# A change to a kernel

A Trainium2 kernel in Tile for eight cores. Each change is traced through the code before it is run; then its result is given, and at the end why.

## The inputs

From the reference program:

~~~python
kernel_name = 'mk_adaln_d1_jaxref_r4_7e2388'
~~~

The reference program's inputs, by name, type and shape, before any split over the cores:

~~~text
L0_attn_query: bfloat16 [4, 2048, 256]
L0_attn_Wq: bfloat16 [256, 256]
L0_attn_Wk: bfloat16 [256, 256]
L0_attn_Wv: bfloat16 [256, 256]
L0_attn_Wo: bfloat16 [256, 256]
L0_attn_lambda_q1: bfloat16 [8]
L0_attn_lambda_k1: bfloat16 [8]
L0_attn_lambda_q2: bfloat16 [8]
L0_attn_lambda_k2: bfloat16 [8]
L0_attn_subln_w: bfloat16 [16]
L0_ffn_weight: bfloat16 [256, 256]
L0_c: bfloat16 [4, 256]
L0_wmod: bfloat16 [256, 1536]
~~~

## The kernel

This version passes the check below. Parts that the changes do not touch are left out, as marked.

~~~python
# ... lines 1 to 3 stand in the diff
from concourse.libnrt import PhysicalAddress, get_dma_mask_from_physical, logical_to_physical_core_id
from concourse.masks import make_identity
F32 = mybir.dt.float32
BF16 = mybir.dt.bfloat16
I16 = mybir.dt.int16
AF = mybir.ActivationFunctionType
ALU = mybir.AluOpType
AX = mybir.AxisListType
LAMBDA_INIT = float(0.8 - 0.6 * np.exp(-0.3 * 12))
EPS = 1e-5
QSCALE = float(8 ** -0.5 * 128.0 * np.log2(np.e))
# ... lines 15 to 23 left out
def kernel(tc, ins, outs):
    nc = tc.nc
    out = outs[0]
    xq = ins["L0_attn_query"]
    pid = nc.partition_id()
    half = pid % 2
    with (
        tc.tile_pool(name="const", bufs=1) as cp,
# ... lines 32 to 40 stand in the diff
        wmod_v = ins["L0_wmod"][:, :].rearrange("(o p) f -> p o f", p=128)
        cT = cp.tile([128, 2], BF16, name="cT")
        lamv = cp.tile([128, 4, 8], BF16, name="lamv")
        subrow = cp.tile([128, 16], BF16, name="subrow")
        def load_x(hx, j):
            src_off = half * 1024 if hx == 0 else (1 - half) * 1024
            xv = xq[0, bass.ds(src_off, 1024), :].rearrange("(p t) e -> p t e", p=128)
            nc.sync.dma_start(out=x_t[hx][:, 4 * j:4 * j + 4, :], in_=xv[:, 4 * j:4 * j + 4, :])
        def load_w(name, eng):
            t = cp.tile([128, 2, 256], BF16, name="n_" + name)
            eng.dma_start(out=t[:], in_=ins[name][:, :].rearrange("(o p) e -> p o e", p=128))
            return t
# ... lines 53 to 62 stand in the diff
        for j, nm in enumerate(("q1", "k1", "q2", "k2")):
            nc.sync.dma_start(out=lamv[:, j, :],
                              in_=ins["L0_attn_lambda_" + nm][:].partition_broadcast(128))
        nc.sync.dma_start(out=subrow[:], in_=ins["L0_attn_subln_w"][:].partition_broadcast(128))
        nc.sync.dma_start(out=wmod[:, :, 512:1536], in_=wmod_v[:, :, 512:1536])
        wo_n = load_w("L0_attn_Wo", nc.sync)
        wf_n = load_w("L0_ffn_weight", nc.sync)
        ident = cp.tile([128, 128], BF16, name="ident")
        epsb = cp.tile([128, 1], F32, name="epsb")
        nc.gpsimd.memset(epsb[:], EPS)
        make_identity(nc, ident[:])
        mask4 = cp.tile([128, 4], F32, name="mask4")
        v_t = [cp.tile([128, 4, 16, 32], BF16, name=f"v{sc}") for sc in range(4)]
        v0_t = [cp.tile([128, 4, 16, 32], BF16, name=f"w{sc}") for sc in range(4)]
        ones = cp.tile([128, 128], F32, name="ones")
        def v_pads(sc):
            for vt, one in ((v_t[sc], 1.0), (v0_t[sc], C0)):
                nc.gpsimd.memset(vt[:].bitcast(F32)[:, :, :, 8:16], 0.0)
                nc.gpsimd.memset(vt[:, :, :, 16:17], one)
        mod = cp.tile([128, 12], F32, name="mod")
        opc = cp.tile([128, 4], F32, name="opc")
        silu = cp.tile([128, 2], BF16, name="silu")
        kT = [cp.tile([128, 2, 512], BF16, name=f"kT{sc}") for sc in range(4)]
        qm = [cp.tile([128, 2, 4, 512], BF16, name=f"qm{t}") for t in range(2)]
# ... lines 87 to 99 stand in the diff
                                     rhs=silu[:, o:o + 1], start=(o == 0), stop=(o == 1))
            nc.vector.tensor_copy(mod[:, j0:j1], pmod[:, j0:j1])
        def transpose_w(src, pt):
            for o in range(2):
                for e in range(2):
                    nc.tensor.transpose(pt[:, 256 * e + 128 * o:256 * e + 128 * o + 128],
                                        src[:, o, 128 * e:128 * e + 128], ident[:])
        def bn(sc, ts):
            if sc not in lnb:
                lnb[sc] = wp.tile([128, 4, 2], F32, name="mv")
            for t in ts:
                st = wp.tile([128, 6], F32, name="st")
                nc.vector.bn_stats(out=st[:], in_=x_t[sc // 2][:, (sc % 2) * 4 + t, :])
                nc.vector.bn_aggr(out=lnb[sc][:, t, :], in_=st[:])
        def ln_scal(mv):
            rs = wp.tile([128, 4], F32, name="rs")
            rstd_of(rs[:], mv[:, :, 1], 1.0)
            nmr = wp.tile([128, 4], F32, name="nmr")
            nc.vector.scalar_tensor_tensor(out=nmr[:], in0=mv[:, :, 0], scalar=-1.0, in1=rs[:],
                                           op0=ALU.mult, op1=ALU.mult)
            return rs, nmr
        def ln_norm(sc, engs):
            rs, nmr = ln_scal(lnb.pop(sc))
            xh = wp.tile([128, 4, 256], BF16, name="xh")
            for t in range(4):
                engs[t].tensor_scalar(out=xh[:, t, :], in0=x_t[sc // 2][:, (sc % 2) * 4 + t, :],
# ... lines 126 to 139 stand in the diff
                                     scale=opc[:, k + e:k + e + 1])
            else:
                nc.vector.tensor_scalar(out=dst, in0=px, scalar1=opc[:, k + e:k + e + 1],
                                        scalar2=mod[:, 3 * k + e:3 * k + e + 1], op0=ALU.mult, op1=ALU.add)
        def proj(dst, w, sc, f):
            for e in range(2):
                nc.tensor.matmul(dst, lhsT=w[:, 256 * e + 128 * f:256 * e + 128 * f + 128], rhs=xTs[sc][:, e, :],
                                 start=(e == 0), stop=(e == 1))
        def v_mm(pv, sc, tp):
            for t in range(2):
                for e in range(2):
                    nc.tensor.matmul(pv[:, 256 * t:256 * t + 256],
                                     lhsT=xTs[sc][:, e, 128 * (2 * tp + t):128 * (2 * tp + t) + 128],
                                     rhs=wvT[:, 256 * e:256 * e + 256], start=(e == 0), stop=(e == 1))
            return v_t[sc][:, 2 * tp:2 * tp + 2, :, 0:16], pv[:].rearrange("p (t h d) -> p t h d", t=2, d=16)
        def v0_of(sc):
            nc.gpsimd.tensor_scalar(out=v0_t[sc][:, :, :, 0:16], in0=v_t[sc][:, :, :, 0:16],
                                    scalar1=C0, scalar2=0.0, op0=ALU.mult, op1=ALU.add)
        def mask_q(eng, tch, c, i):
            eng.tensor_scalar(out=qm[tch][:, c, i, :], in0=qts[(tch, c)][:], scalar1=mask4[:, i:i + 1],
                              scalar2=0.0, op0=ALU.mult, op1=ALU.add)
        cf = cp.tile([128, 2], F32, name="cf")
        sg = cp.tile([128, 2], F32, name="sg")
        wkT = cp.tile([128, 512], BF16, name="wkT")
        wqT = cp.tile([128, 512], BF16, name="wqT")
        wvT = cp.tile([128, 512], BF16, name="wvT")
        pool_ops, vec_ops = nc.gpsimd, nc.vector
# ... lines 167 to 213 stand in the diff
                pk = bank("pk")
                proj(pk[:], wkT, sc, 0)
                nc.vector.tensor_copy(kT[sc][:, 0, :], pk[:])
            return [tr, k0] + v_items(sc)
        def v_items(sc):
            def vv(tp):
                pv = bank("pv")
                nc.vector.tensor_copy(*v_mm(pv, sc, tp))
                if tp == 1:
                    v0_of(sc)
            return [lambda: vv(0), lambda: vv(1)]
        def k1(sc):
            pk = bank("pk")
            proj(pk[:], wkT, sc, 1)
            nc.vector.tensor_copy(kT[sc][:, 1, :], pk[:])
        def q_item(tch, c):
            pq = bank("pq")
            proj(pq[:], wqT, tch, c)
            qts[(tch, c)] = wp.tile([128, 512], BF16, name="qt", bufs=4)
            nc.vector.tensor_copy(qts[(tch, c)][:], pq[:])
# ... lines 234 to 240 stand in the diff
        subs = cp.tile([128, 1], F32, name="subs")
        wabs = cp.tile([128, 2, 256], F32, name="wabs")
        wsum = cp.tile([128, 1], F32, name="wsum")
        wsc = cp.tile([128, 1], F32, name="wsc")
        hsc = cp.tile([128, 2], F32, name="hsc")
        gsc = cp.tile([128, 2], F32, name="gsc")
        tpos = cp.tile([128, 2, 256], BF16, name="tpos")
        tneg = cp.tile([128, 2, 256], BF16, name="tneg")
        def w_lam():
            lp = cp.tile([128, 2, 8], F32, name="lp")
            ls = cp.tile([128, 2], F32, name="ls")
            nc.vector.tensor_mul(lp[:, 0, :], lamv[:, 0, :], lamv[:, 1, :])
            nc.vector.tensor_mul(lp[:, 1, :], lamv[:, 2, :], lamv[:, 3, :])
            nc.vector.tensor_reduce(out=ls[:], in_=lp[:], op=ALU.add, axis=AX.X)
            nc.scalar.activation(ls[:], ls[:], AF.Exp)
# ... lines 256 to 262 stand in the diff
                g, ab = gate[:, k:k + 2], g_abs[:, k:k + 2]
                nc.vector.scalar_tensor_tensor(out=ab, in0=mod[:, j:j + 2], scalar=-1.0, in1=mod[:, j:j + 2],
                                               op0=ALU.mult, op1=ALU.max)
                nc.vector.tensor_scalar(out=g, in0=mod[:, j:j + 2], scalar1=0.0, scalar2=2.0,
                                        op0=ALU.is_ge, op1=ALU.mult)
            nc.vector.tensor_scalar_max(g_abs[:], g_abs[:], 0.25)
            nc.vector.scalar_tensor_tensor(out=gate[:], in0=gate[:], scalar=-1.0, in1=g_abs[:],
                                           op0=ALU.add, op1=ALU.mult)
        def w_sub():
            sel = cp.tile([128, 16], F32, name="sel")
            nc.vector.tensor_reduce(out=sel[:], in_=ident[:].rearrange("p (j d) -> p d j", d=16),
                                    op=ALU.add, axis=AX.X)
            nc.vector.tensor_mul(sel[:], sel[:], subrow[:])
            nc.vector.tensor_reduce(out=subs[:], in_=sel[:], op=ALU.add, axis=AX.X)
            nc.vector.tensor_scalar_mul(subs[:], subs[:], 1.0 - LAMBDA_INIT)
        def w_o1():
            for o in range(2):
                nc.vector.tensor_scalar_mul(wo_s[:, o, :], wo_n[:, o, :], gate[:, o:o + 1])
        def w_o2():
            pt = bank("pt", "d", BF16)
            transpose_w(wo_s, pt)
            nc.vector.tensor_scalar_mul(woT[:].rearrange("p e f -> p (e f)"), pt[:, 0:512], subs[:, 0:1])
        def w_f1():
            nc.vector.scalar_tensor_tensor(out=wabs[:], in0=wf_n[:], scalar=-1.0, in1=wf_n[:],
                                           op0=ALU.mult, op1=ALU.max)
        def w_f2():
            nc.vector.tensor_reduce(out=wsum[:], in_=wabs[:], op=ALU.add, axis=AX.XY)
        def w_f3():
            pws = bank("pws")
            nc.tensor.matmul(pws[:, 0:1], lhsT=ones[:], rhs=wsum[:], start=True, stop=True)
            nc.vector.tensor_scalar(out=wsc[:], in0=pws[:, 0:1], scalar1=1.0 / 65536.0, scalar2=EPS,
                                    op0=ALU.mult, op1=ALU.max)
# ... lines 295 to 297 left out
        def w_f4():
            nc.vector.tensor_scalar(out=tpos[:], in0=wf_n[:], scalar1=hsc[:, 0:1], scalar2=None, op0=ALU.is_gt)
            nc.vector.tensor_scalar(out=tneg[:], in0=wf_n[:], scalar1=hsc[:, 1:2], scalar2=None, op0=ALU.is_lt)
        def w_f5():
            nc.vector.tensor_sub(tpos[:], tpos[:], tneg[:])
        def w_f6():
            for o in range(2):
                nc.vector.tensor_scalar_mul(tpos[:, o, :], tpos[:, o, :], gsc[:, o:o + 1])
        def w_f7():
            pt = bank("pt", "d", BF16)
            transpose_w(tpos, pt)
            nc.vector.tensor_copy(wfT[:].rearrange("p e f -> p (e f)"), pt[:, 0:512])
        def masks2(tch, c, i):
            mask_q(vec_ops, tch, c, i)
            mask_q(vec_ops, tch, c, i + 1)
        yt = [cp.tile([128, 4, 256], BF16, name=f"y{t}") for t in range(2)]
        x2 = cp.tile([128, 4, 256], F32, name="x2")
# ... lines 315 to 321 stand in the diff
            ut = wp.tile([128, 16, 32], F32, name="ut", bufs=3)
            nc.vector.transpose(out=ut[:].rearrange("p b d -> p (b d)"), in_=av[:])
            rec = recs[tch][:, 4 * c + i, :]
            def scaled(k):
                un = wp.tile([128, 16, 16], F32, name=f"un{k}")
                nc.vector.tensor_mul(un[:], ut[:, :, 0:16],
                                     pair["rec"].unsqueeze(2).to_broadcast([128, 16, 16]))
                pair[k] = un
            def even():
                nc.vector.reciprocal(out=rec, in_=ut[:, :, 16])
                pair["rec"] = rec
                scaled(0)
            def odd():
                nc.vector.reciprocal(out=rec, in_=ut[:, :, 16])
                rl = wp.tile([128, 16], F32, name="rl")
                nc.vector.tensor_scalar_mul(rl[:], rec, nlam[:, 0:1])
                pair["rec"] = rl[:]
                scaled(1)
            def odd2():
                at = wp.tile([128, 16, 16], F32, name="at")
                nc.vector.tensor_add(at[:], pair[0][:], pair[1][:])
                pair["at"] = at
            def odd3():
                sq = wp.tile([128, 16, 16], F32, name="sq", bufs=1)
                nc.vector.tensor_mul(sq[:], pair["at"][:], pair["at"][:])
                ms = wp.tile([128, 16], F32, name="ms")
                nc.vector.tensor_reduce(out=ms[:], in_=sq[:], op=ALU.add, axis=AX.X)
                pair["ms"] = ms
            def odd4():
                rstd_of(pair["ms"][:], pair["ms"][:], 1.0 / 16.0)
            def odd5():
                nc.vector.tensor_mul(an[:, c, :, i // 2, :], pair["at"][:],
                                     pair["ms"][:].unsqueeze(2).to_broadcast([128, 16, 16]))
            def odd6():
                nc.vector.transpose(out=aT[:, c, :], in_=an[:, c].rearrange("p b i d -> p (b i d)"))
            urgent.extend([even] if i % 2 == 0 else [odd, odd2, odd3, odd4, odd5] + ([odd6] if i == 3 else []))
        def epi_items(tch):
            mv = {}
            def po(t):
                p = bank("po")
                for k in range(2):
                    for e in range(2):
                        nc.tensor.matmul(p[:, 256 * k:256 * k + 256],
                                         lhsT=aT[:, e, 128 * (t + k):128 * (t + k) + 128], rhs=woT[:, e, :],
                                         start=(e == 0), stop=(e == 1))
                nc.vector.tensor_tensor(out=x2[:, t:t + 2, :], in0=p[:].rearrange("p (t f) -> p t f", t=2),
                                        in1=x_t[0][:, 4 * tch + t:4 * tch + t + 2, :], op=ALU.add)
            def stats(t):
                if t == 0:
                    mv["mv"] = wp.tile([128, 4, 2], F32, name="mv")
                st = wp.tile([128, 6], F32, name="st")
                nc.vector.bn_stats(out=st[:], in_=x2[:, t, :])
                nc.vector.bn_aggr(out=mv["mv"][:, t, :], in_=st[:])
            def scal():
                mv["rs"], mv["nmr"] = ln_scal(mv["mv"])
                mv["xh"] = wp.tile([128, 4, 256], BF16, name="xh")
            def norm(t):
                nc.vector.tensor_scalar(out=mv["xh"][:, t, :], in0=x2[:, t, :],
                                        scalar1=mv["rs"][:, t:t + 1], scalar2=mv["nmr"][:, t:t + 1],
# ... lines 381 to 387 stand in the diff
            def pf(t):
                p = bank("pf")
                for k in range(2):
                    for e in range(2):
                        nc.tensor.matmul(p[:, 256 * k:256 * k + 256],
                                         lhsT=mv["xT"][:, e, 128 * (t + k):128 * (t + k) + 128], rhs=wfT[:, e, :],
# ... lines 394 to 407 stand in the diff
            def early():
                for t in range(4):
                    nc.tensor.matmul(accs[t], lhsT=ident[:], rhs=x_t[0][:, 4 * tch + t, :], start=True, stop=False)
                    part(t, 0, False, False)
            def late():
                for t in range(4):
                    part(t, 1, False, True)
                xh = wp.tile([128, 4, 256], BF16, name="xh")
                xT = wp.tile([128, 2, 512], BF16, name="xT", bufs=1)
                mv = wp.tile([128, 4, 2], F32, name="mv")
                rs = wp.tile([128, 4], F32, name="rs")
                nmr = wp.tile([128, 4], F32, name="nmr")
                def a(t):
                    st = wp.tile([128, 6], F32, name="st")
                    nc.vector.bn_stats(out=st[:], in_=accs[t])
                    nc.vector.bn_aggr(out=mv[:, t, :], in_=st[:])
                    rstd_of(rs[:, t:t + 1], mv[:, t, 1:2], 1.0)
                def b(t):
                    nc.vector.scalar_tensor_tensor(out=nmr[:, t:t + 1], in0=mv[:, t, 0:1], scalar=-1.0,
# ... lines 427 to 440 stand in the diff
                def d(t):
                    nc.scalar.copy(yt[tch][:, t, :], accs[t])
                for k in range(7):
                    for fn, lag in ((a, 0), (b, 1), (c, 2), (d, 3)):
                        if 0 <= k - lag < 4:
# ... lines 446 to 485 stand in the diff
        dve_t = {}
        avs = {}
        left = {}
        ready = {}
        def s_mm(dst, tch, c, i, s, r):
            nc.tensor.matmul(dst, lhsT=kT[s // 4][32 * r:32 * r + 32, c, 128 * (s % 4):128 * (s % 4) + 128],
# ... lines 492 to 498 stand in the diff
        def act_exp(n, sp):
            m = len(steps[n][3])
            et = ep.tile([128, 3, 512], BF16, name="et")
            nc.scalar.activation(et[:, 0:m, :], sp[:, 0:m, :], AF.Exp, scale=EXP_SCALE)
            ex[n] = et
        def dve_scores(n):
            tch, c, i, items, dv = steps[n]
            sd = bank("sd")
# ... lines 507 to 515 stand in the diff
            if k == 0:
                return False
            fi = dp.tile([128, 2, 512], I16, name="fi", bufs=2)
            nc.vector.tensor_scalar(out=fi[:], in0=ti[:], scalar1=0x7F, scalar2=0x3F80,
# ... lines 520 to 611 stand in the diff
        order.__exit__(None, None, None)
        send(1)
~~~

## The check

Each version is built for the chip and then run in the instruction-level simulator with its race detector on. The run must end, and the outputs must be finite and agree with the reference within bounds. A version can fail by a data race, a semaphore race, a deadlock, NaN or inf, wrong values, a read of memory that it has not written, or a refusal by the build. The simulator fills memory that was never written with NaN and refuses most reads of bytes that still belong to an earlier tile. Tile gives a tile its slot at its first write; tiles of one tag take their slots in the order in which the code first writes them, while other ready work may be reordered; a deadlock over slots is found when the kernel is built. The race detector takes semaphore waits and drains, with what follows from them, as order. Queue order serves between TensorE's matmuls and transposes, except in the row-tile case below; on another engine it does not order a compute instruction's write after an earlier compute instruction's read, whatever the distance. It also counts as data races, when nothing orders them, two engines on one PSUM bank and 32-partition quadrant, reads included; two matmuls from different row tiles of one tiling mode into one bank and quadrant; and two Pool instructions in which different Q7 cores both read or both write the same 16 partitions, the cores being counted from each operand's start partition. A wait on an engine's compute instruction covers its earlier compute instructions. Most reads of SBUF or PSUM bytes last written under another tensor's name are refused, padding included.

## Change 1, to the kernel above

~~~diff
--- before.py
+++ after.py
@@ -1,3 +1,5 @@
+import contextlib
+from collections import deque
 import numpy as np
 import concourse.bass as bass
 from concourse import mybir
@@ -32,9 +34,9 @@
         tc.tile_pool(name="work", bufs=2) as wp,
         tc.tile_pool(name="epool", bufs=8) as ep,
         tc.tile_pool(name="dpool", bufs=4) as dp,
-        tc.tile_pool(name="ps_s", bufs=2, space=bass.MemoryType.PSUM) as ps_s,
-        tc.tile_pool(name="ps_a", bufs=1, space=bass.MemoryType.PSUM) as ps_a,
+        contextlib.ExitStack() as stack,
     ):
+        PSUM = bass.MemoryType.PSUM
         nc.scalar.preload_act_table_set("natural_log_exp_and_others")
         x_t = [cp.tile([128, 8, 256], BF16, name=f"x{hx}") for hx in range(2)]
         wmod = cp.tile([128, 2, 1536], BF16, name="wmod")
@@ -53,10 +55,10 @@
         nc.scalar.dma_start(out=cT[:], in_=ins["L0_c"][0, :].rearrange("(o p) -> p o", p=128),
                             allow_slow_non_contiguous=True)
         wk_n = load_w("L0_attn_Wk", nc.scalar)
+        nc.scalar.dma_start(out=wmod[:, :, 0:512], in_=wmod_v[:, :, 0:512])
         load_x(0, 0)
-        nc.scalar.dma_start(out=wmod[:, :, 0:512], in_=wmod_v[:, :, 0:512])
-        wq_n = load_w("L0_attn_Wq", nc.scalar)
-        wv_n = load_w("L0_attn_Wv", nc.scalar)
+        wq_n = load_w("L0_attn_Wq", nc.sync)
+        wv_n = load_w("L0_attn_Wv", nc.sync)
         load_x(0, 1)
         load_x(1, 0)
         load_x(1, 1)
@@ -87,13 +89,13 @@
         xTs = [cp.tile([128, 2, 512], BF16, name=f"xT{sc}") for sc in range(4)]
         qts = {}
         lnb = {}
+        ps = {}
         def bank(name, tag="d", dt=F32):
-            return ps_a.tile([128, 512 if dt == F32 else 1024], dt, name=name, tag=tag)
+            return ps["a"].tile([128, 512 if dt == F32 else 1024], dt, name=name, tag=tag)
         def rstd_of(dst, src, scale):
             nc.scalar.activation(dst, src, AF.Ln, bias=epsb[:, 0:1], scale=scale)
             nc.scalar.activation(dst, dst, AF.Exp, scale=-0.5)
-        def mod_part(j0, j1, tag):
-            pmod = bank("pmod", tag)
+        def mod_part(j0, j1, pmod):
             for j in range(j0, j1):
                 for o in range(2):
                     nc.tensor.matmul(pmod[:, j:j + 1], lhsT=wmod[:, o, 128 * j:128 * j + 128],
@@ -126,14 +128,11 @@
                                       scalar1=rs[:, t:t + 1], scalar2=nmr[:, t:t + 1],
                                       op0=ALU.mult, op1=ALU.add)
             lnb[sc] = xh
-        def x_tr(sc, tag):
-            px = bank("px", tag, BF16)
+        def x_tr(sc, px0, px1):
             xh = lnb.pop(sc)
-            for t in range(4):
-                for e in range(2):
-                    nc.tensor.transpose(px[:, 512 * e + 128 * t:512 * e + 128 * t + 128],
-                                        xh[:, t, 128 * e:128 * e + 128], ident[:])
-            return px
+            for e, px in ((0, px0), (1, px1)):
+                for t in range(4):
+                    nc.tensor.transpose(px[:, 128 * t:128 * t + 128], xh[:, t, 128 * e:128 * e + 128], ident[:])
         def x_affine(dst, px, e, k, on_act):
             if on_act:
                 nc.scalar.activation(dst, px, AF.Identity, bias=mod[:, 3 * k + e:3 * k + e + 1],
@@ -167,47 +166,57 @@
         ET = mybir.EngineType
         order = tc.manual_schedule(engines={ET.PE, ET.Activation, ET.DVE, ET.Pool})
         order.__enter__()
-        nc.vector.tensor_copy(cf[:], cT[:])
-        nc.scalar.activation(sg[:], cf[:], AF.Exp, scale=-1.0)
-        nc.vector.tensor_scalar_add(sg[:], sg[:], 1.0)
-        nc.vector.reciprocal(out=sg[:], in_=sg[:])
-        nc.vector.tensor_mul(silu[:], sg[:], cf[:])
-        ptk = bank("ptk", "d", BF16)
-        transpose_w(wk_n, ptk)
-        nc.scalar.copy(wkT[:], ptk[:, 0:512])
-        nc.vector.tensor_reduce(
-            out=mask4[:], in_=ident[:].rearrange("p (r i d) -> p i r d", r=4, i=4),
-            op=ALU.add, axis=AX.XY)
-        nc.vector.tensor_scalar_mul(mask4[:], mask4[:], QSCALE)
-        bn(0, range(4))
-        mod_part(0, 4, "a")
-        nc.vector.tensor_scalar_add(opc[:, 0:2], mod[:, 2:4], 1.0)
-        ptq = bank("ptq", "d", BF16)
-        transpose_w(wq_n, ptq)
-        ln_norm(0, (vec_ops, vec_ops, pool_ops, vec_ops))
-        nc.scalar.copy(wqT[:], ptq[:, 0:512])
-        px0 = x_tr(0, "a")
-        x_affine(xTs[0][:, 0, :], px0[:, 0:512], 0, 0, False)
-        x_affine(xTs[0][:, 1, :], px0[:, 512:1024], 1, 0, True)
-        pkq = ps_s.tile([128, 3, 512], F32, name="pkq", tag="s")
-        proj(pkq[:, 0, :], wkT, 0, 0)
-        proj(pkq[:, 1, :], wqT, 0, 0)
-        ptv = bank("ptv", "d", BF16)
-        transpose_w(wv_n, ptv)
-        nc.scalar.copy(kT[0][:, 0, :], pkq[:, 0, :])
-        nc.vector.tensor_scalar_mul(qm[0][:, 0, 0, :], pkq[:, 1, :], mask4[:, 0:1])
-        nc.scalar.copy(wvT[:], ptv[:, 0:512])
-        qts[(0, 0)] = wp.tile([128, 512], BF16, name="qt", bufs=4)
-        nc.vector.tensor_copy(qts[(0, 0)][:], pkq[:, 1, :])
-        v_pads(0)
-        for sc in range(1, 4):
-            v_pads(sc)
-        nc.gpsimd.memset(ones[:], 1.0)
-        every = cp.tile([128, 8, 1024], BF16, name="every")
-        nc.gpsimd.memset(every[:].bitcast(F32), 0.0)
+        with tc.tile_pool(name="ps_p", bufs=1, space=PSUM) as pp:
+            def pbank(name, dt=BF16):
+                return pp.tile([128, 1024 if dt == BF16 else 512], dt, name=name)
+            ptk, ptq, ptv = pbank("ptk"), pbank("ptq"), pbank("ptv")
+            pmod = pbank("pmod0", F32)
+            px0, px1 = pbank("px0"), pbank("px1")
+            pk, pq = pbank("pk0", F32), pbank("pq0", F32)
+            nc.vector.tensor_copy(cf[:], cT[:])
+            nc.scalar.activation(sg[:], cf[:], AF.Exp, scale=-1.0)
+            nc.vector.tensor_scalar_add(sg[:], sg[:], 1.0)
+            nc.vector.reciprocal(out=sg[:], in_=sg[:])
+            nc.vector.tensor_mul(silu[:], sg[:], cf[:])
+            nc.vector.tensor_reduce(
+                out=mask4[:], in_=ident[:].rearrange("p (r i d) -> p i r d", r=4, i=4),
+                op=ALU.add, axis=AX.XY)
+            nc.vector.tensor_scalar_mul(mask4[:], mask4[:], QSCALE)
+            transpose_w(wk_n, ptk)
+            nc.scalar.copy(wkT[:], ptk[:, 0:512])
+            mod_part(0, 4, pmod)
+            bn(0, range(4))
+            transpose_w(wq_n, ptq)
+            ln_norm(0, (vec_ops, vec_ops, pool_ops, vec_ops))
+            nc.vector.tensor_scalar_add(opc[:, 0:2], mod[:, 2:4], 1.0)
+            nc.scalar.copy(wqT[:], ptq[:, 0:512])
+            x_tr(0, px0, px1)
+            x_affine(xTs[0][:, 0, :], px0[:, 0:512], 0, 0, False)
+            x_affine(xTs[0][:, 1, :], px1[:, 0:512], 1, 0, True)
+            proj(pk[:], wkT, 0, 0)
+            proj(pq[:], wqT, 0, 0)
+            nc.scalar.copy(kT[0][:, 0, :], pk[:])
+            bn(1, range(2))
+            nc.vector.tensor_scalar_mul(qm[0][:, 0, 0, :], pq[:], mask4[:, 0:1])
+            transpose_w(wv_n, ptv)
+            nc.scalar.copy(wvT[:], ptv[:, 0:512])
+            qts[(0, 0)] = wp.tile([128, 512], BF16, name="qt", bufs=4)
+            nc.vector.tensor_copy(qts[(0, 0)][:], pq[:])
+            v_pads(0)
+            bn(1, range(2, 4))
+            ln_norm(1, (pool_ops, pool_ops, pool_ops, pool_ops))
+            for sc in range(1, 4):
+                v_pads(sc)
+            nc.gpsimd.memset(ones[:], 1.0)
+            every = cp.tile([128, 8, 1024], BF16, name="every")
+            nc.gpsimd.memset(every[:].bitcast(F32), 0.0)
+        ps["a"] = stack.enter_context(tc.tile_pool(name="ps_a", bufs=1, space=PSUM, reuse_waits="tile"))
+        ps_s = tc.tile_pool(name="ps_s", bufs=2, space=PSUM, reuse_waits="tile")
+        ps["s"] = ps_s.__enter__()
         def prep_items(sc):
             def tr():
-                px = x_tr(sc, "d")
+                px = bank("px", "d", BF16)
+                x_tr(sc, px[:, 0:512], px[:, 512:1024])
                 for e in range(2):
                     x_affine(xTs[sc][:, e, :], px[:, 512 * e:512 * e + 512], e, 0, False)
             def k0():
@@ -234,7 +243,6 @@
         gate = cp.tile([128, 4], F32, name="gate")
         g_abs = cp.tile([128, 4], F32, name="g_abs")
         nlam = cp.tile([128, 1], F32, name="nlam")
-        woT0 = cp.tile([128, 512], BF16, name="woT0")
         woT = cp.tile([128, 2, 256], BF16, name="woT")
         wfT = cp.tile([128, 2, 256], BF16, name="wfT")
         wo_s = cp.tile([128, 2, 256], BF16, name="wo_s")
@@ -256,7 +264,7 @@
             nc.vector.tensor_sub(nlam[:], ls[:, 1:2], ls[:, 0:1])
             nc.vector.tensor_scalar_add(nlam[:], nlam[:], -LAMBDA_INIT)
         def w_mod():
-            mod_part(4, 12, "d")
+            mod_part(4, 12, bank("pmod"))
             nc.vector.tensor_scalar_add(opc[:, 2:4], mod[:, 8:10], 1.0)
         def w_gate():
             for k, j in ((0, 4), (2, 10)):
@@ -315,7 +323,6 @@
         an = cp.tile([128, 2, 16, 2, 16], BF16, name="an")
         aT = cp.tile([128, 2, 512], BF16, name="aT")
         recs = [cp.tile([128, 8, 16], F32, name=f"recs{t}") for t in range(2)]
-        from collections import deque
         urgent, bg = deque(), deque()
         pair = {}
         def finish_group(tch, c, i, av):
@@ -381,7 +388,8 @@
                                         op0=ALU.mult, op1=ALU.add)
             def tr():
                 lnb["x2"] = mv["xh"]
-                px = x_tr("x2", "d")
+                px = bank("px", "d", BF16)
+                x_tr("x2", px[:, 0:512], px[:, 512:1024])
                 mv["xT"] = wp.tile([128, 2, 512], BF16, name="xT", bufs=1)
                 for e in range(2):
                     x_affine(mv["xT"][:, e, :], px[:, 512 * e:512 * e + 512], e, 2, False)
@@ -394,14 +402,12 @@
                                          start=(e == 0), stop=(e == 1))
                 nc.vector.tensor_tensor(out=yt[tch][:, t:t + 2, :], in0=p[:].rearrange("p (t f) -> p t f", t=2),
                                         in1=x2[:, t:t + 2, :], op=ALU.add)
-            return ([lambda: po(0), lambda: po(2)] + [lambda t=t: stats(t) for t in range(4)] + [scal]
-                    + [lambda t=t: (norm(t), norm(t + 1)) for t in (0, 2)]
-                    + [tr, lambda: pf(0), lambda: pf(2)])
-        def epi_last(tch):
-            acc = ps_s.tile([128, 3, 512], F32, name="acc", tag="s")
-            acc2 = ps_s.tile([128, 3, 512], F32, name="acc2", tag="s")
-            accs = [acc[:, 0, 0:256], acc[:, 1, 0:256], acc[:, 2, 0:256], acc2[:, 0, 0:256]]
-            pxs = [acc2[:, 1, :].bitcast(BF16), acc2[:, 2, :].bitcast(BF16)]
+            return ([(1, lambda: po(0)), (1, lambda: po(2))] + [(0, lambda t=t: stats(t)) for t in range(4)]
+                    + [(0, scal)] + [(0, lambda t=t: (norm(t), norm(t + 1))) for t in (0, 2)]
+                    + [(1, tr), (1, lambda: pf(0)), (1, lambda: pf(2))])
+        def epi_last(tch, pt):
+            accs = [pt.tile([128, 512], F32, name=f"acc{t}")[:, 0:256] for t in range(4)]
+            pxs = [pt.tile([128, 1024], BF16, name=f"pxl{t}") for t in range(2)]
             def part(t, e, start, stop):
                 nc.tensor.matmul(accs[t], lhsT=aT[:, e, 128 * t:128 * t + 128], rhs=woT[:, e, :],
                                  start=start, stop=stop)
@@ -427,14 +433,14 @@
                                                    in1=rs[:, t:t + 1], op0=ALU.mult, op1=ALU.mult)
                     nc.scalar.activation(xh[:, t, :], accs[t], AF.Identity, bias=nmr[:, t:t + 1],
                                          scale=rs[:, t:t + 1])
+                    if t >= 2:
+                        pxs.append(bank("pxl", "da"[t - 2], BF16))
                     for e in range(2):
-                        nc.tensor.transpose(pxs[t // 2][:, 512 * (t % 2) + 128 * e:512 * (t % 2) + 128 * e + 128],
+                        nc.tensor.transpose(pxs[t][:, 128 * e:128 * e + 128],
                                             xh[:, t, 128 * e:128 * e + 128], ident[:])
                 def c(t):
                     for e in range(2):
-                        x_affine(xT[:, e, 128 * t:128 * t + 128],
-                                 pxs[t // 2][:, 512 * (t % 2) + 128 * e:512 * (t % 2) + 128 * e + 128],
-                                 e, 2, False)
+                        x_affine(xT[:, e, 128 * t:128 * t + 128], pxs[t][:, 128 * e:128 * e + 128], e, 2, False)
                     for e in range(2):
                         nc.tensor.matmul(accs[t], lhsT=xT[:, e, 128 * t:128 * t + 128], rhs=wfT[:, e, :],
                                          start=False, stop=(e == 1), skip_group_check=True)
@@ -446,40 +452,55 @@
                             fn(k - lag)
             return early, late
         def send(tch):
-            with tc.collective(replica_groups=[list(range(8))], shared_outs=[every[:]], sems=1,
+            halves = range(2)
+            with tc.collective(replica_groups=[list(range(8))], shared_outs=[every[:]], sems=2,
                                alternate_barrier_sems=True) as cc:
-                (recv,) = cc.sems
                 for arm in tc.SwitchCoreId([ET.Pool]):
                     rank = arm.logical % 8
-                    odd = arm.node_id_4 & 1
-                    phys = [logical_to_physical_core_id(arm.logical - rank + r, odd, trn_type="TRN2")
+                    phys = [logical_to_physical_core_id(arm.logical - rank + r, arm.node_id_4 & 1, trn_type="TRN2")
                             for r in range(8)]
                     masks = [get_dma_mask_from_physical(phys[r], phys[0]) for r in range(8)]
                     if rank:
                         pa = PhysicalAddress.from_phys(phys[0], node_id=arm.node_id_4)
-                        cc.remote_dma(every[:, rank, :], yt[tch][:].rearrange("p t f -> p (t f)"),
-                                      remote_sem=recv, pid=pa.pnc, routing_id=pa.rid,
-                                      dma_engine_mask=masks[rank])
+                        for h in halves:
+                            cc.remote_dma(every[:, rank, 512 * h:512 * h + 512],
+                                          yt[tch][:, 2 * h:2 * h + 2, :].rearrange("p t f -> p (t f)"),
+                                          remote_sem=cc.sems[h], pid=pa.pnc, routing_id=pa.rid,
+                                          dma_engine_mask=masks[rank])
                     else:
-                        cc.wait_entry_barrier(synchronizes=[every[:]])
-                        cc.wait_inc(recv, sum(m.bit_count() for m in masks[1:]), acquire=[every[:]])
-            ov = out[:, :, :].rearrange("b (h p t) f -> p b h t f", h=2, p=128)
-            for b in range(4):
-                for hh in range(2):
-                    src = (yt[tch][:] if b + hh == 0 else
-                           every[:, 2 * b + hh, :].rearrange("p (t f) -> p t f", t=4))
-                    nc.sync.dma_start(out=ov[:, b, hh, 4 * tch:4 * tch + 4, :], in_=src)
+                        cc.wait_entry_barrier(synchronizes=[])
+                        for h in halves:
+                            cc.wait_inc(cc.sems[h], sum(m.bit_count() for m in masks[1:]),
+                                        acquire=[every[:, 1:8, 512 * h:512 * h + 512]])
+            ov = out[:, :, :].rearrange("b (h p t) f -> p (b h) t f", h=2, p=128)
+            for h in halves:
+                t0 = 4 * tch + 2 * h
+                nc.sync.dma_start(out=ov[:, 0, t0:t0 + 2, :], in_=yt[tch][:, 2 * h:2 * h + 2, :])
+                nc.sync.dma_start(out=ov[:, 1:8, t0:t0 + 2, :],
+                                  in_=every[:, 1:8, 512 * h:512 * h + 512].rearrange("p r (t f) -> p r t f", t=2))
         steps = []
         first = [(s, r) for s in range(16) for r in range(4)]
         for j in range(0, 64, 3):
             steps.append((0, 0, 0, first[j:j + 3], None))
         n_first = len(steps)
+        wide = {(0, 0, 1), (0, 0, 2), (1, 0, 0), (1, 0, 1)}
         for tch in range(2):
             for c in range(2):
                 for i in range(4):
-                    if (tch, c, i) != (0, 0, 0):
-                        for s in range(16):
-                            steps.append((tch, c, i, [(s, r) for r in range(4) if r != i], (s, i)))
+                    key = (tch, c, i)
+                    if key == (0, 0, 0):
+                        continue
+                    if key in wide:
+                        dve = [(s, i) for s in range(16) if s not in (3, 7, 11)]
+                        act = [(s, r) for s in range(16) for r in range(4) if (s, r) not in dve]
+                        free = {3, 7, 11, 15}
+                    else:
+                        last = key == (1, 1, 3)
+                        dve = [(s, (s + 1) % 4 if last and s >= 10 else i) for s in range(16)]
+                        act = [(s, r) for s in range(16) for r in range(4) if (s, r) not in dve]
+                        free = set()
+                    for k in range(len(act) // 3):
+                        steps.append((tch, c, i, act[3 * k:3 * k + 3], None if k in free else dve.pop(0)))
         n_steps = len(steps)
         LAG = 6
         ex = {}
@@ -492,7 +513,7 @@
                              rhs=qm[tch][32 * r:32 * r + 32, c, i, :], start=True, stop=True)
         def act_scores(n):
             tch, c, i, items, dv = steps[n]
-            sp = ps_s.tile([128, 3, 512], F32, name="sp", tag="s")
+            sp = ps["s"].tile([128, 3, 512], F32, name="sp", tag="s")
             for k, (s, r) in enumerate(items):
                 s_mm(sp[:, k, :], tch, c, i, s, r)
             return sp
@@ -507,9 +528,11 @@
             s_mm(sd[:], tch, c, i, *dv)
             return sd
         def dve_exp(n, sd):
-            k = (n - n_first) % 2
+            k = dve_t["n"] % 2
+            dve_t["n"] += 1
             if k == 0:
                 dve_t["t"] = dp.tile([128, 2, 512], I16, name="ti", bufs=2)
+                dve_t["first"] = n
             ti = dve_t["t"]
             nc.vector.tensor_scalar(out=ti[:, k, :], in0=sd[:], scalar1=T_BIAS, scalar2=0.0,
                                     op0=ALU.add, op1=ALU.max)
@@ -520,92 +543,132 @@
                                     op0=ALU.bitwise_and, op1=ALU.bitwise_or)
             gi = dp.tile([128, 2, 512], I16, name="gi")
             qq = dp.tile([128, 2, 512], BF16, name="qq")
-            eng = nc.vector if n == n_steps - 1 else nc.gpsimd
-            if n == n_steps - 1:
+            on_dve = n >= n_steps - 5 or n <= dve_t["pool_busy"]
+            def square(eng):
                 eng.tensor_tensor(out=qq[:], in0=ti[:].bitcast(BF16), in1=fi[:].bitcast(BF16), op=ALU.mult)
+            if on_dve:
+                square(nc.vector)
             nc.vector.tensor_scalar(out=gi[:], in0=ti[:], scalar1=0x7F80, scalar2=None, op0=ALU.bitwise_and)
-            if n != n_steps - 1:
-                eng.tensor_tensor(out=qq[:], in0=ti[:].bitcast(BF16), in1=fi[:].bitcast(BF16), op=ALU.mult)
-            for d in range(2):
-                dve_t[n - 1 + d] = (gi[:, d, :].bitcast(BF16), qq[:, d, :])
+            if not on_dve:
+                square(nc.gpsimd)
+            for d, m in enumerate((dve_t["first"], n)):
+                dve_t[m] = (gi[:, d, :].bitcast(BF16), qq[:, d, :])
             return True
-        def do_av(n):
-            tch, c, i, items, dv = steps[n]
-            key = (tch, c, i)
+        dve_t.update(n=0, pool_busy=-1)
+        def av_mm(n, s, r, lhs, rhs, more=False):
+            tch, c, i = key = steps[n][0:3]
             if key not in avs:
                 avs[key] = bank("av", "a")
-                left[key] = 64
-                ready[key] = set()
-            av, et = avs[key], ex.pop(n)
-            def mm(s, r, lhs, rhs, start, stop):
-                nc.tensor.matmul(av[32 * r:32 * r + 32, :],
-                                 lhsT=lhs[s // 4][:, s % 4, (16 * c + 4 * r + i) // 2, :],
-                                 rhs=rhs, start=start, stop=stop)
-            for k, (s, r) in enumerate(items):
-                mm(s, r, v_t, et[:, k, :], s == 0, s == 15)
-            left[key] -= len(items)
-            if dv is not None:
+                left[key] = [16] * 4
+            first = left[key][r] == 16 and not more
+            if not more:
+                left[key][r] -= 1
+            stop = left[key][r] == 0 and (more or lhs is v_t)
+            nc.tensor.matmul(avs[key][32 * r:32 * r + 32, :],
+                             lhsT=lhs[s // 4][:, s % 4, (16 * c + 4 * r + i) // 2, :],
+                             rhs=rhs, start=first, stop=stop)
+        def av_act(n):
+            for k, (s, r) in enumerate(steps[n][3]):
+                av_mm(n, s, r, v_t, ex[n][:, k, :])
+            del ex[n]
+        def av_dve(n):
+            if steps[n][4] is not None:
                 g, qv = dve_t.pop(n)
-                mm(*dv, v0_t, g, dv[0] == 0, False)
-                mm(*dv, v_t, qv, False, dv[0] == 15)
-                left[key] -= 1
-            if left[key] == 0:
-                finish_group(tch, c, i, av)
-                if (tch, c, i) == (0, 1, 3):
+                av_mm(n, *steps[n][4], v0_t, g)
+                av_mm(n, *steps[n][4], v_t, qv, True)
+        def av_done(n):
+            key = steps[n][0:3]
+            if left[key] == [0] * 4:
+                left[key] = None
+                finish_group(*key, avs[key])
+                if key == (0, 1, 3):
                     bg.extend(epi_items(0))
-                    bg.append(lambda: send(0))
+                    bg.append((0, send0))
+        def send0():
+            dve_t["pool_busy"] = now[0] + 8
+            send(0)
+        now = [0]
         P, V = pool_ops, vec_ops
-        slot = {
-            0: v_items(0)[0:1],
-            1: v_items(0)[1:2] + [lambda: bn(1, range(2))],
-            2: [lambda: bn(1, range(2, 4)), lambda: ln_norm(1, (P, P, P, P))],
-            15: [lambda: mask_q(P, 0, 0, 1), lambda: k1(0)],
-            16: [lambda: mask_q(P, 0, 0, 2), lambda: k1(1)],
-            17: [lambda: mask_q(P, 0, 0, 3), lambda: k1(2)],
-            18: [lambda: k1(3)],
-            19: [lambda: q_item(0, 1)],
-            20: [lambda: q_item(1, 0)],
-            21: [lambda: q_item(1, 1)],
-        }
-        for sc in range(1, 4):
-            for k, it in enumerate(prep_items(sc)):
-                slot.setdefault(3 + 4 * (sc - 1) + k, []).append(it)
-            if sc < 3:
-                slot[3 + 4 * (sc - 1)].append(lambda sc=sc: bn(sc + 1, range(2)))
-                slot[4 + 4 * (sc - 1)].append(lambda sc=sc: bn(sc + 1, range(2, 4)))
-                slot[5 + 4 * (sc - 1)].append(lambda sc=sc: ln_norm(sc + 1, (P, P, P, P)))
-        bg.append(w_lam)
+        p1, p2, p3 = prep_items(1), prep_items(2), prep_items(3)
+        v0i = v_items(0)
+        def bn_at(sc, t):
+            return lambda: bn(sc, (t,))
+        slot = [
+            [v0i[0]],
+            [v0i[1], bn_at(2, 0)],
+            [p1[0], bn_at(2, 1)],
+            [p1[1], bn_at(2, 2)],
+            [p1[2], bn_at(2, 3), lambda: ln_norm(2, (P, P, P, P))],
+            [p1[3], bn_at(3, 0)],
+            [bn_at(3, 1), bn_at(3, 2), bn_at(3, 3)],
+            [lambda: ln_norm(3, (P, P, P, P))],
+            [p2[0]],
+            [p2[1]],
+            [p2[2]],
+            [p2[3]],
+            [p3[0]],
+            [p3[1]],
+            [p3[2]],
+            [p3[3], lambda: mask_q(V, 0, 0, 1)],
+            [lambda: k1(0), lambda: mask_q(V, 0, 0, 2)],
+            [lambda: k1(1), lambda: mask_q(V, 0, 0, 3)],
+            [lambda: k1(2)],
+            [lambda: k1(3)],
+            [lambda: q_item(0, 1)],
+            [lambda: q_item(1, 0)],
+        ]
+        bg.append((0, w_lam))
+        bg.append((1, lambda: q_item(1, 1)))
         for i in (0, 2):
-            bg.append(lambda i=i: masks2(0, 1, i))
-        bg.extend([w_mod, w_gate, w_sub, w_o1, w_o2, w_f1, w_f2, w_f3, w_f4, w_f5, w_f6, w_f7])
+            bg.append((0, lambda i=i: masks2(0, 1, i)))
+        bg.extend([(1, w_mod), (0, w_gate), (0, w_sub), (0, w_o1), (1, w_o2), (0, w_f1), (0, w_f2), (1, w_f3),
+                   (0, w_f4), (0, w_f5), (0, w_f6), (1, w_f7)])
         for c in range(2):
             for i in (0, 2):
-                bg.append(lambda c=c, i=i: masks2(1, c, i))
-        av_at = {}
+                bg.append((0, lambda c=c, i=i: masks2(1, c, i)))
+        act_at, dve_at = {}, {}
         for n in range(n_steps):
-            av_at.setdefault(n + (2 if n < n_first else LAG), []).append(n)
+            lag = 2 if n < n_first else LAG
+            if steps[n][0:3] == (1, 1, 3):
+                act_at.setdefault(n + max(2, LAG - (n - (n_steps - 16)) // 2), []).append(n)
+            else:
+                act_at.setdefault(n + lag, []).append(n)
+            dve_at.setdefault(n + lag, []).append(n)
+        def avs_of(n):
+            for m in act_at.pop(n, []):
+                av_act(m)
+            for m in dve_at.pop(n, []):
+                av_dve(m)
+                av_done(m)
+        def free_bank(n):
+            return n > n_first and steps[n - 1][4] is None
         for n in range(n_steps):
+            now[0] = n
             sp = act_scores(n)
-            sd = dve_scores(n - 1) if n > n_first else None
+            sd = dve_scores(n - 1) if n > n_first and steps[n - 1][4] is not None else None
             act_exp(n, sp)
             busy = dve_exp(n - 1, sd) if sd is not None else False
-            for m in av_at.pop(n, []):
-                do_av(m)
+            avs_of(n)
             if n < n_first:
-                for fn in slot.pop(n, []):
+                for fn in slot[n]:
                     fn()
-            elif not busy:
-                if urgent:
-                    urgent.popleft()()
-                elif bg:
-                    bg.popleft()()
+                continue
+            if busy:
+                continue
+            if bg and bg[0][0] and (free_bank(n) or not any(free_bank(m) for m in range(n, min(n + 12, n_steps)))):
+                bg.popleft()[1]()
+            elif urgent:
+                urgent.popleft()()
+            elif bg and not bg[0][0]:
+                bg.popleft()[1]()
+        ps_s.__exit__(None, None, None)
+        pt = stack.enter_context(tc.tile_pool(name="ps_t", bufs=1, space=PSUM, reuse_waits="tile"))
         dve_exp(n_steps - 1, dve_scores(n_steps - 1))
         assert not bg and not urgent
-        early, late = epi_last(1)
+        early, late = epi_last(1, pt)
         early()
-        for n in sorted(av_at):
-            for m in av_at[n]:
-                do_av(m)
+        for n in range(n_steps, n_steps + LAG + 1):
+            avs_of(n)
         while urgent:
             urgent.popleft()()
         late()
~~~

### Trace

1. Hunks in the diff's order:
 - Imports; the Wq and Wv loads change queue, and the `wmod` load changes order.
 - The PSUM pools become `ps_p` (8 names), then `ps_a` (tags d, a) with `ps_s` (2 × 3 banks), then `ps_t`.
 - `mod_part` and `x_tr` take PSUM tiles as arguments.
 - The preamble is rewritten, with `bn(1)` and `ln_norm(1)` moved in.
 - `woT0` goes; `epi_items` returns (flag, fn) pairs.
 - `epi_last` uses six `ps_t` tiles plus tags d and a.
 - `send` works in halves with two semaphores and `synchronizes=[]`.
 - The step list gains `wide` groups; DVE pairing uses a counter; AV counts per r.
 - The slot list, the `bg` policy and the AV lags are new.

2. PSUM space. `ps_p` holds ptk, ptq, ptv, pmod0, px0, px1, pk0, pq0: eight tiles of 2 KiB, which is 8 banks. It closes before `ps_a` (2 banks) and `ps_s` (2 × 3 banks) open, again 8. `ps_s.__exit__` comes before `ps_t`, which needs 4 + 2 banks. The sums fit.

3. Preamble names. `mod_part(0, 4, pmod)` reads `wmod` columns 0 to 511, which one DMA loads. `opc[:, 0:2]` is written before `x_affine`. `px1[:, 0:512]` is filled by four transposes for e=1. `ln_norm(1)` follows `bn(1, range(2, 4))`. Each read has its writer earlier.

4. Step counts. First group: 22 steps, n = 0 to 21. A wide group has 13 DVE items and 64 - 13 = 51 ACT items, so 17 steps, of which 4 are free; 13 pops empty the list. Another group has 16 + 48, so 16 steps. For the last group, s = 10 to 15 take r = 3, 0, 1, 2, 3, 0: still 16 distinct pairs. Starts: (0,0,1) 22, (0,0,2) 39, (0,0,3) 56, (0,1,0) 72, (0,1,1) 88, (0,1,2) 104, (0,1,3) 120, (1,0,0) 136. DVE items total 4·13 + 11·16 = 228, which is even, so the final one closes a pair.

5. Do the first 22 slots meet their readers? kT[1] is first read at n=5 (item 16) and written in slot 3. kT[2] is read at n=10 and written in slot 9. kT[3] is read at n=16 and written in slot 13. V of chunk 1 is used at n=7 and written in slots 4 and 5; chunk 3 is used at n=18 and written in slots 14 and 15. The masks for (0,0,1..3) stand in slots 15 to 17. All are earlier.

6. Accumulation flags. `first = left[key][r] == 16 and not more` gives one start per 32-partition output quadrant r. The Trainium skill's PSUM page limits the clear to the bank and the quadrants written, so the four r strips do not disturb each other. `stop` falls on the last product, since v0 alone never stops. The flags hold.

7. Buffers: a pair's second item at step n is written at loop n+1 and read at n+6; `gi` and `qq` have four slots, so a slot returns about eight steps later. `et` has eight slots and is read within six. In the last group the ACT lag falls 6, 6, 5, 5, so its first AV comes at 256, after (1,1,2) ends at 255. No cycle appears.

8. Next the `bg` policy. `free_bank(n)` is true where `steps[n - 1][4] is None`: n = 26, 30, 34, 38, 43, 47, 51, 55, then 140, 144, 148, 152 and so on. By hand: 22 w_lam, 23 even, 26 q_item(1,1), 28 and 30 masks2(0,1,·), 34 w_mod, 36 w_gate, 38 w_sub, 39 w_o1, 43 w_o2. Group (0,0,1) ends at 44, so odd to odd5 run at 44, 46, 47, 49, 51. Then 52 w_f1, 54 w_f2, 55 w_f3, 57 w_f4, 59 w_f5, 61 even, 63 w_f6, 65 w_f7 (no free bank within 12), and masks2(1,·) at 67, 69, 71, 73. Every mask precedes its scores, at 72 and 136. `bg` is then empty.

9. What happens where (0,1,3) ends? Its last step is 135, so `av_done` runs at n = 141. It calls `finish_group`, which puts `[odd, odd2, odd3, odd4, odd5] + [odd6]` on `urgent`, and then `bg.extend(epi_items(0))`, whose head is `(1, lambda: po(0))`. Of 26 + 80 = 106 earlier DVE items the count is even, so steps 136, 137, 138 are k = 0, 1, 0, step 139 is free, and step 140 is k = 1.
 - n=141: step 140 closes a pair, busy.
 - n=142: step 141 is k=0. `bg[0][0]` is 1, but `free_bank(142)` is false and 144 is near, so `urgent` gives `odd`.
 - n=143: step 142 is k=1, busy.
 - n=144: step 143 is 136 + 7, in `free`, so its dv is None; sd is None and busy False. `free_bank(144)` is true, so the first branch runs `po(0)` ahead of `urgent`.

10. Does `po(0)` need what `urgent` still holds? It multiplies `lhsT=aT[:, e, 128 * (t + k):...]` for e = 0 and 1. `aT[:, 0, :]` came from `odd6` of (0,0,3). `aT[:, 1, :]` is written only by `nc.vector.transpose(out=aT[:, c, :], ...)` in `odd6` with c=1, and for tch 0 that is still queued behind odd2 to odd5. `aT` is a one-buffer `cp` tile with no memset in the printed lines and no earlier `odd6` with c=1, so those bytes have no writer. `manual_schedule` keeps PE in code order, and Tile can order a read only after writes already traced. The old policy took `urgent` before `bg`, which kept `odd6` ahead of `po`; the new first branch removes that order. The second `po(2)` would come at 148, also before odd6: 145 odd2, 147 odd3 at best.

11. Remaining places. `send`: 7 senders with their mask counts on each of two semaphores, matching each `wait_inc`; the acquire ranges equal the later DMA's reads. What `synchronizes=[]` releases is not decidable from the printed lines. `epi_last`: `pxs.append` gives indices 2 and 3 in tags d and a, whose earlier tiles have been read by DVE.

12. Weighing: the read of `aT[:, 1, 0:256]` at n=144 is fixed by the code's order and is met on every schedule. It is an unwritten read, with NaN in `x2` as its consequence. The forecast is a failure by a read of never-written memory; NaN as the reported form is the nearest alternative.

Verdict before the run: it reads memory that it has not written, or goes out of bounds (chance of passing: 4 in 100).

### Result

The version read memory that it had not written, or went out of bounds.

~~~text
concourse.bass_interp.WorkerFailure: Worker process crashed during simulation: 1 (exit code 1), 2 (exit code 1), 3 (exit code 1), 4 (exit code 1), 5 (exit code 1), 6 (exit code 1), 7 (exit code 1), 8 (exit code 1)
Worker 1 raised RuntimeError: Attempt to read data for sbuf tensor aT_330 (id: 83) accessed memory that's uninitialized
(The other workers' errors are in this exception's `raised`, and on stderr.)
~~~

## Trying a fix

Steps 9 and 10 found this fault. The uninitialized read of `aT_330` in the message is `po(0)` at n=144 reading `aT[:, 1, :]` while its writer, `odd6` with c=1, still stands in `urgent`. The new first branch set it off; flagged items that read nothing from `urgent` may keep it.

~~~diff
--- before.py
+++ after.py
@@ -403,5 +403,5 @@
                 nc.vector.tensor_tensor(out=yt[tch][:, t:t + 2, :], in0=p[:].rearrange("p (t f) -> p t f", t=2),
                                         in1=x2[:, t:t + 2, :], op=ALU.add)
-            return ([(1, lambda: po(0)), (1, lambda: po(2))] + [(0, lambda t=t: stats(t)) for t in range(4)]
+            return ([(2, lambda: po(0)), (2, lambda: po(2))] + [(0, lambda t=t: stats(t)) for t in range(4)]
                     + [(0, scal)] + [(0, lambda t=t: (norm(t), norm(t + 1))) for t in (0, 2)]
                     + [(1, tr), (1, lambda: pf(0)), (1, lambda: pf(2))])
@@ -656,5 +656,6 @@
             if busy:
                 continue
-            if bg and bg[0][0] and (free_bank(n) or not any(free_bank(m) for m in range(n, min(n + 12, n_steps)))):
+            if (bg and bg[0][0] and (bg[0][0] == 1 or not urgent)
+                    and (free_bank(n) or not any(free_bank(m) for m in range(n, min(n + 12, n_steps))))):
                 bg.popleft()[1]()
             elif urgent:
~~~

The six urgent items now run at 142, 144, 145, 147, 148 and 150, then `po(0)` at 152 and `po(2)` at 157, long before `odd6` of (1,0,3) rewrites `aT[:, 0, :]` at 217. `tr` follows at 171, the `pf` items at 173 and 175, and `send0` at 187, so both queues empty before the assert. The main risk is hidden: `synchronizes=[]` may leave the second send's remote writes unordered after the first send's output reads. Chance of passing: 72 in 100.

The patched version passed the check.

The run confirms that holding both `po` items until `urgent` is empty cures the unwritten read; the patched version was not run on a chip. The free banks at 144 and 148 go to `urgent` items, and the `po` items take those at 152 and 157. Flag 2 on `po(2)` changes nothing at these steps: it stands behind `po(0)`, and `urgent` is empty at 157. The feared second fault from `synchronizes=[]` was not reported.

## Why change 1 failed

The deciding rule is one of tracing: a read traced before its write cannot wait for it, and `manual_schedule` keeps each listed engine in code order. Before the change, `if urgent:` stood ahead of `elif bg:`, and that alone protected this read. A chip, not run, would multiply whatever those SBUF bytes hold into the tch 0 output, so it is harmed too.

The trace in hindsight. Steps 9 and 10 decided it and hold. Recounted: 26 + 80 = 106 earlier DVE items; steps 136, 137, 138, 140, 141, 142 take k = 0, 1, 0, 1, 0, 1; free banks fall at 140, 144, 148 and 152. The `bg` schedule of step 8, the 228 items and the last group's start at 250 also hold. Step 12 left open in which form the fault would be reported; the result shows a refused read, not NaN. Step 11 left `synchronizes=[]` open because the printed lines do not define it; the patched version keeps it and passes, which closes it for the simulator only.

To carry over. When a change lets one work queue overtake another, list for each item that can now go first which tiles it reads and writes, and whether a writer of a tile that it reads, or a reader or writer of a tile that it writes, still sits in the overtaken queue, then step the loop by hand at the moment both queues fill.
